# A change to a kernel

A Trainium2 kernel in raw Bass. Each change is traced through the code before it is run; then its result is given, and at the end why.

## The inputs

From the reference program:

~~~python
kernel_name = 'mk_macaron_d1_jaxref_r8_e6e42c'
~~~

The reference program's inputs, by name, type and shape:

~~~text
L0_attn_x: float32 [32, 256, 128]
L0_attn_norm_w: float32 [128]
L0_attn_in_proj_w: float32 [512, 128]
L0_attn_conv_w: float32 [256, 1, 4]
L0_attn_conv_b: float32 [256]
L0_attn_x_proj_w: float32 [160, 256]
L0_attn_dt_proj_w: float32 [256, 128]
L0_attn_dt_proj_b: float32 [256]
L0_attn_A_log: float32 [256, 16]
L0_attn_D_param: float32 [256]
L0_attn_out_proj_w: float32 [128, 256]
L0_ffn_Wg: float32 [128, 8]
L0_ffn_bg: float32 [8]
L0_ffn_W1: float32 [8, 128, 128]
L0_ffn_b1: float32 [8, 128]
L0_ffn_W2: float32 [8, 128, 128]
L0_ffn_b2: float32 [8, 128]
~~~

## The kernel

This version passes the check below. Parts that the changes do not touch are left out, as marked.

~~~python
from contextlib import ExitStack
import concourse.bass as bass
import numpy as np
from concourse import mybir
F32 = mybir.dt.float32
BF16 = mybir.dt.bfloat16
ALU = mybir.AluOpType
ACT = mybir.ActivationFunctionType
AX_X = mybir.AxisListType.X
P = 128
H = 128
L = 256
NTOK = 32 * L
CH = 2 * L
NB = CH // L
J = CH // P
NCH = NTOK // CH
DI = 256
HF = DI // P
N = 16
SLOTS = N
K = 4
R = 128
E = 8
BIG = 1.0e30
LN_EPS, RMS_EPS = 1e-5, 1e-6
FIRST, LAST = -3, NCH + 1
LOOP0, LOOP1 = 2, NCH - 4
G_SEQ = [("ln_p", 1, 1), ("out", 0, -1), ("x1", 1, 1), ("x0", 0, 1), ("z0", 0, 1), ("z1", 1, 1),
         ("dtx", 0, 1), ("bc", 1, 1), ("y_f1", 0, 2), ("dt0", 0, 1), ("dt1", 1, 1), ("y_f2", 0, -2),
         ("ln_f1", 1, 3), ("ln_f2", 0, -1), ("gate_f1", 1, 3), ("gate_f2", 0, -1),
         ("oh_f1", 1, 3), ("oh_f2", 0, -1)]
G_AT = {name: (bank, off) for name, bank, off in G_SEQ}
UNITS = [0, 2, 1, 2, 2, 2, 2, 1, 1, 2, 1, 0, 0, 0, 0, 0]
UNITS[8] += 2 * E - sum(UNITS)
FRONT = {0: 3, 1: -1}
EXPERT = {0: 2, 1: -2}
def g_uses(i, name):
    bank = G_AT[name][0]
    n = sum(0 <= k + off < NCH for k in range(FIRST, i) for _, b, off in G_SEQ if b == bank)
    for other, b, off in G_SEQ:
        if other == name:
            return n
        n += b == bank and 0 <= i + off < NCH
G_EACH = [sum(b == bank for _, b, _ in G_SEQ) for bank in range(2)]
class Iteration:
    def __init__(self, i0, turn=None):
        self.i0, self.turn = i0, turn
    def value(self, at_i0, each):
        return at_i0 if self.turn is None else at_i0 + 2 * each * self.turn
    def has(self, off):
        return 0 <= self.i0 + off < NCH
    def wait(self, eng, sem, off, each, k):
        n = each * (self.i0 + off) + k
        if n > 0:
            eng.wait_ge(sem, self.value(n, each))
    def wait_full(self, eng, g_full, name):
        bank = G_AT[name][0]
        eng.wait_ge(g_full[bank], self.value(g_uses(self.i0, name) + 1, G_EACH[bank]))
    def wait_read(self, eng, g_free, name):
        bank = G_AT[name][0]
        eng.wait_ge(g_free[bank], self.value(g_uses(self.i0, name) + 1, G_EACH[bank]))
    def wait_free(self, eng, g_free, name):
        bank, n = G_AT[name][0], g_uses(self.i0, name)
        if n > 0:
            eng.wait_ge(g_free[bank], self.value(n, G_EACH[bank]))
    def tiles(self, off, j=0, n=J):
        return bass.ds(self.value(J * (self.i0 + off) + j, J), n)
def schedule(eng, body):
    for i in range(FIRST, LOOP0):
        body(Iteration(i))
    with eng.Fori(0, (LOOP1 - LOOP0) // 2) as turn:
        body(Iteration(LOOP0, turn))
        body(Iteration(LOOP0 + 1, turn))
    for i in range(LOOP0 + (LOOP1 - LOOP0) // 2 * 2, LAST + 1):
        body(Iteration(i))
def slot_units(s):
    at = sum(UNITS[:s])
    return [(u // E, u % E) for u in range(at, at + UNITS[s])]
def macaron_kernel(nc, x, winT, wxT, wdtT, woT, norm_w, conv_w, conv_b, dt_b, a_log, d_param,
                   wg, bg, w1, b1, w2, b2, ident, rank, pick, diag, block, out):
    with ExitStack() as ctx:
        def sb(name, shape, dt=F32):
            return ctx.enter_context(nc.sbuf_tensor(name, shape, dt))
        def psum(name, shape):
            return ctx.enter_context(nc.psum_tensor(name, shape, F32))
        def sem(name):
            return ctx.enter_context(nc.semaphore(name))
        X = sb("X", [P, NCH * J, H])
        Win = sb("Win", [P, 2 * DI])
# ... lines 91 to 97 left out
        Bdt = sb("Bdt", [P, HF])
        A = sb("A", [P, HF, N])
        D = sb("D", [P, HF])
# ... lines 101 to 103 left out
        W2 = sb("W2", [P, E, H])
        b_part = sb("b_part", [3 * E, 2, P], BF16)
        Lm = sb("Lm", [3 * E, E, P], BF16)
        Id = sb("Id", [P, P])
        Idb = sb("Idb", [P, P], BF16)
        Rank = sb("Rank", [P, J * E])
        Pick = sb("Pick", [3 * 2 * N, 2 * N, P], BF16)
        ticket = sb("ticket", [P, 2])
        eps = sb("eps", [P, 2, J])
        half = sb("half", [P, 2 * J])
        stat = sb("stat", [P, 3, J, 6])
        mv = sb("mv", [P, 3, J, 2])
        vt = sb("vt", [P, 3, J])
# ... lines 117 to 120 left out
        xrT = sb("xrT", [P, CH])
# ... lines 122 to 131 left out
        T3 = sb("T3", [3 * 2 * N, 2, CH], BF16)
        sp = sb("sp", [P, HF, CH])
        dt = sb("dt", [P, HF, NB, L])
        dtx = sb("dtx", [P, 2, HF, CH])
        dA = sb("dA", [P, N, HF, NB, L])
        hb = sb("hb", [P, 4, HF, CH])
        pair = sb("pair", [P, 2, HF, CH])
        y2 = sb("y2", [P, HF, CH])
        set_buf = [hb[0:3 * E, k].rearrange("p h t -> p (h t)") for k in range(3)]
        Diag = set_buf[0].rearrange("p (e i) -> p e i", e=E)
        Block = set_buf[1].rearrange("p (e i) -> p e i", e=E)
        b_raw = set_buf[2][:, 0:2 * P].rearrange("p (n i) -> p n i", n=2)
        b_rest = set_buf[2][:, 2 * P:4 * P].rearrange("p (n i) -> p n i", n=2)
# ... lines 145 to 148 left out
        G = [psum(f"G{b}", [P, CH]) for b in range(2)]
        PH = psum("PH", [P, CH])
        PY = psum("PY", [P, CH])
        PB = psum("PB", [P, CH])
        PC = psum("PC", [P, CH])
        Y = psum("Y", [P, HF, CH])
# ... lines 155 to 162 left out
        g_full = [sem(f"g{b}_full") for b in range(2)]
        g_free = [sem(f"g{b}_free") for b in range(2)]
# ... lines 165 to 181 left out
        relu = sem("relu")
# ... lines 183 to 185 left out
        decay = sem("decay")
        b_full = sem("b_full")
        c_full = sem("c_full")
        bx = sem("bx")
        scan = sem("scan")
        prod = sem("prod")
        paired = sem("paired")
        summed = sem("summed")
        yd = sem("yd")
        gated = sem("gated")
        loads = [(Win[:, :], winT), (Wx[:, :, :], wxT[:, 0:R].rearrange("(k p) m -> p k m", p=P)),
                 *[(Wbc[:, :, 2 * N * r:2 * N * (r + 1)], wxT[:, R:R + 2 * N].rearrange("(k p) m -> p k m", p=P))
                   for r in range(3)],
                 (Wdt[:, :], wdtT), (Wo[:, :, :], woT.rearrange("(k p) m -> p k m", p=P)),
                 (Wn[:, :], norm_w), (Wc[:, :, :], conv_w.rearrange("(k p) m -> p k m", p=P)),
                 (Bc[:, :], conv_b), (Bdt[:, :], dt_b),
                 (A[:, :, :], a_log.rearrange("(k p) m -> p k m", p=P)), (D[:, :], d_param),
                 (Wg[:, :], wg), (Bg[:, :], bg),
                 (W1[:, :, :], w1.rearrange("e h i -> h e i")), (W2[:, :, :], w2.rearrange("e i h -> i e h")),
                 *[(b_raw[E * r:E * (r + 1), n, :], b) for r in range(3) for n, b in enumerate((b1, b2))],
                 (Diag[:, :, :], diag), (Block[:, :, :], block), (Id[:, :], ident),
                 (Rank[:, :], rank), (Pick[:, :, :], pick)]
        N_ZERO = 7
        N_SET = 8
        blk = ctx.enter_context(nc.Block())
        @blk.sync
        def _(sp_):
            for dst, src in loads:
                sp_.dma_start(dst, src).then_inc(weights_in, 16)
            xd = x.rearrange("(t p) h -> p t h", p=P)
            od = out.rearrange("(t p) h -> p t h", p=P)
# ... lines 217 to 226 left out
        def _(pe):
            pe.wait_ge(set_up, N_SET)
            pe.wait_ge(weights_in, 16 * len(loads))
            def transposes(it, name, src):
                b = G_AT[name][0]
                it.wait_free(pe, g_free, name)
                for j in range(J):
                    last = nc.tensor.transpose(G[b][:, P * j:P * (j + 1)], src(j), Id[:, :])
                last.then_inc(g_full[b], 1)
            def product(it, name, rows, terms, wait=True):
                b = G_AT[name][0]
                it.wait_free(pe, g_free, name)
                for k, (lhsT, rhs) in enumerate(terms):
                    last = nc.tensor.matmul(G[b][0:rows, :], lhsT, rhs, start=k == 0, stop=k == len(terms) - 1)
                last.then_inc(g_full[b], 1)
# ... lines 242 to 255 left out
            def second_product(it, w, e):
                off = EXPERT[w]
                it.wait(pe, gelu[w], off, E, e + 1)
                if e == 0:
                    if w == 0:
                        it.wait(pe, y_copied[1], -3, 1, 1)
                    elif it.i0 + 2 < NCH:
                        it.wait(pe, y_copied[0], 2, 1, 1)
                    else:
                        pe.wait_ge(y_copied[0], NCH)
                    nc.tensor.matmul(PY[:, :], b_part[:, 1, :], ohT[:, w, :], start=True, stop=False)
                nc.tensor.matmul(PY[:, :], W2[:, e, :], hs[:, e % 2, :], start=False, stop=e == E - 1) \
                    .then_inc(w2_done[w], 1)
            def y_transposes(it, w):
                it.wait(pe, y_copied[w], EXPERT[w], 1, 1)
                transposes(it, f"y_f{w + 1}", lambda j: yT[:, P * j:P * (j + 1)])
            def broadcast_b(it, off, n):
                c = (it.i0 + off) % 2
                if n == 0:
                    it.wait(pe, t_ready, off, 1, 1)
                it.wait(pe, bx, off, N, n)
                nc.tensor.matmul(PB[:, :], Pick[:, n, :], T3[:, c, :], start=True, stop=True).then_inc(b_full, 1)
            def broadcast_c(it, n):
                it.wait(pe, prod, 0, N, n)
                nc.tensor.matmul(PC[:, :], Pick[:, N + n, :], T3[:, it.i0 % 2, :], start=True, stop=True) \
                    .then_inc(c_full, 1)
            def sum_pair(it, off, q):
                if q == 0:
                    it.wait(pe, yd, off, HF, 0)
                it.wait(pe, paired, off, N // 2, q + 1)
                for h in range(HF):
                    last = nc.tensor.matmul(Y[:, h, :], Id[:, :], pair[:, q % 2, h, :],
                                            start=q == 0, stop=q == N // 2 - 1)
                last.then_inc(summed, 1)
            def body(it):
                waiting = []
                for s in range(SLOTS):
                    if it.has(0):
                        broadcast_c(it, s)
# ... lines 295 to 298 left out
                    for w, e in slot_units(s):
                        if it.has(EXPERT[w]):
                            first_product(it, w, e)
                            waiting.append((w, e))
                        while len(waiting) > 1:
                            second_product(it, *waiting.pop(0))
                    if not slot_units(s) or (0, E - 1) in waiting and not it.has(EXPERT[1]):
                        while waiting:
                            second_product(it, *waiting.pop(0))
                    if s == 1 and it.has(-1):
                        sum_pair(it, -1, N // 2 - 1)
                    if s % 2 and s > 1 and it.has(0):
                        sum_pair(it, 0, (s - 3) // 2)
                    c = (it.i0 + 1) % 2
                    if s == 2 and it.has(1):
                        it.wait(pe, rms_normed, 1, 1, 1)
                        transposes(it, "ln_p", lambda j: xr[:, j, :])
                    if s == 3 and it.has(-1):
                        it.wait(pe, gated, -1, 1, 1)
                        it.wait_free(pe, g_free, "out")
                        for j in range(J):
                            for h in range(HF):
                                last = nc.tensor.matmul(G[0][:, P * j:P * (j + 1)], y2[:, h, P * j:P * (j + 1)],
                                                        Wo[:, h, :], start=h == 0, stop=h == HF - 1)
                        last.then_inc(g_full[0], 1)
                    if s == 3 and it.has(1):
                        it.wait_read(pe, g_free, "ln_p")
                        product(it, "x1", P, [(Win[:, P:2 * P], xrT[:, :])])
                    if s == 4 and it.has(1):
                        product(it, "x0", P, [(Win[:, 0:P], xrT[:, :])])
                    if s == 5 and it.has(1):
                        product(it, "z0", P, [(Win[:, 2 * P:3 * P], xrT[:, :])])
                        product(it, "z1", P, [(Win[:, 3 * P:4 * P], xrT[:, :])])
                    if s == 8 and it.has(1):
                        it.wait(pe, silu_x, 1, 1, 1)
                        xsc = xs[:, c].rearrange("p h b l -> p h (b l)")
                        product(it, "dtx", P, [(Wx[:, h, :], xsc[:, h, :]) for h in range(HF)])
                        product(it, "bc", 3 * 2 * N, [(Wbc[:, h, :], xsc[:, h, :]) for h in range(HF)])
                    if s == 9 and it.has(2):
                        y_transposes(it, 0)
                    if s == 9 and it.has(1):
                        it.wait_read(pe, g_free, "dtx")
                        for h in range(HF):
                            product(it, f"dt{h}", P, [(Wdt[:, P * h:P * (h + 1)], dxs[:, :])])
                    if s == 11 and it.has(-2):
                        y_transposes(it, 1)
                    for w in range(2):
                        if s == 12 and it.has(FRONT[w]):
                            it.wait(pe, normed[w], FRONT[w], 1, 1)
                            transposes(it, f"ln_f{w + 1}", lambda j: xn[:, w, j, :])
                    for w in range(2):
                        if s == 13 and it.has(FRONT[w]):
                            name = f"gate_f{w + 1}"
                            b = G_AT[name][0]
                            it.wait_read(pe, g_free, f"ln_f{w + 1}")
                            for j in range(J):
                                last = nc.tensor.matmul(G[b][:, E * j:E * (j + 1)], xnT[:, w, P * j:P * (j + 1)],
                                                        Wg[:, :], start=True, stop=True)
                            last.then_inc(g_full[b], 1)
                    for w in range(2):
                        if s == 15 and it.has(FRONT[w]):
# ... lines 360 to 369 left out
        def _(act):
# ... lines 371 to 374 left out
            def copy_out(it, name, dst, rows=P):
                b = G_AT[name][0]
                it.wait_full(act, g_full, name)
                nc.scalar.copy(dst, G[b][0:rows, :]).then_inc(g_free[b], 1)
            def y_copy(it, w):
                off = EXPERT[w]
                it.wait(act, w2_done[w], off, E, E)
                if w == 1 and it.has(2):
                    it.wait_full(act, g_full, "y_f1")
                if w == 0 and it.has(-3):
                    Iteration(it.i0 - 1, it.turn).wait_full(act, g_full, "y_f2")
                if w == 1 and not it.has(2) and it.has(-3):
                    Iteration(it.i0 - 1, it.turn).wait_full(act, g_full, "y_f2")
                if w == 0 and not it.has(-3) and it.has(1):
                    Iteration(it.i0 - 1, it.turn).wait_full(act, g_full, "y_f1")
                nc.scalar.copy(yT[:, :], PY[:, :]).then_inc(y_copied[w], 1)
            def decays(it, states):
                for n in states:
                    it.wait(act, scan, 0, N, n + 1)
                    for h in range(HF):
                        nc.scalar.activation(dA[:, n, h, :, 1:L], dt[:, h, :, 1:L], ACT.Exp,
                                             scale=A[:, h, n:n + 1]).then_inc(decay, 1)
            def body(it):
                c = (it.i0 + 1) % 2
                for s in range(SLOTS):
                    for w, e in slot_units(s):
                        if it.has(EXPERT[w]):
                            if e >= 2:
                                it.wait(act, w2_done[w], EXPERT[w], E, e - 1)
                            it.wait(act, pre_act[w], EXPERT[w], E, e + 1)
                            nc.scalar.activation(hs[:, e % 2, :], PH[:, :], ACT.Gelu).then_inc(gelu[w], 1)
                            if w == 1 and e == 1 and it.has(EXPERT[0]):
# ... lines 407 to 411 left out
                    if it.has(1) and s in (3, 4):
                        h = 4 - s
                        b = h
                        it.wait(act, conv, 1, 2 * (K - 1), 0)
                        it.wait(act, yd, -1, HF, HF)
                        it.wait_full(act, g_full, f"x{h}")
                        src = G[b][:, :].rearrange("p (b l) -> p b l", b=NB)
                        nc.scalar.copy(xp[:, h, :, K - 1:K - 1 + L], src)
                        nc.scalar.activation(xs[:, c, h], src, ACT.Identity, scale=Wc[:, h, K - 1:K],
                                             bias=Bc[:, h:h + 1]).then_inc(g_free[b], 1)
                    if s == 7 and it.has(1):
                        it.wait(act, gated, -1, 1, 1)
                        for h in range(HF):
                            it.wait_full(act, g_full, f"z{h}")
                            nc.scalar.activation(zs[:, c, h, :], G[h][:, :], ACT.Silu).then_inc(g_free[h], 1)
                        it.wait(act, conv, 1, 2 * (K - 1), 2 * (K - 1))
                        nc.scalar.activation(xs[:, c], xs[:, c], ACT.Silu).then_inc(silu_x, 1)
                    if s == 8 and it.has(1):
                        if it.has(-1):
                            it.wait_full(act, g_full, "out")
                        copy_out(it, "dtx", dxs[:, :])
                        it.wait(act, prod, -1, N, N)
                        it.wait_full(act, g_full, "bc")
                        nc.scalar.copy(T3[:, c, :], G[1][0:3 * 2 * N, :]).then_inc(t_part, 1)
                        it.wait_read(act, g_free, "bc")
                        nc.scalar.copy(T3[0:2 * 2 * N, c, :], t_rest[0:2 * 2 * N, :]).then_inc(t_part, 1)
                    if s == 10 and it.has(1):
                        it.wait(act, residual, 1, 1, 1)
                        for h in range(HF):
                            it.wait(act, relu, 1, HF, h + 1)
                            nc.scalar.activation(sp[:, h, :], G[h][:, :], ACT.Abs, bias=Bdt[:, h:h + 1]) \
                                .then_inc(g_free[h], 1)
                    if s == 11 and it.has(EXPERT[1]):
                        y_copy(it, 1)
                    if s == 11 and it.has(1):
                        for h in range(HF):
                            it.wait_read(act, g_free, f"dt{h}")
                        nc.scalar.activation(sp[:, :, :], sp[:, :, :], ACT.Exp, scale=-1.0).then_inc(soft, 1)
                        it.wait(act, soft, 1, 2, 1)
                        nc.scalar.activation(sp[:, :, :], sp[:, :, :], ACT.Ln, bias=1.0).then_inc(soft, 1)
                    for w in range(2):
                        if s == 12 and it.has(FRONT[w]):
                            copy_out(it, f"ln_f{w + 1}", xnT[:, w, :])
                    if s == 13 and it.has(1):
                        it.wait(act, dt_ready, 1, 1, 1)
                    if it.has(1) and s >= 13:
                        decays(it, {13: range(0, 5), 14: range(5, 10), 15: range(10, N)}[s])
            schedule(act, body)
        @blk.vector
        def _(dve):
# ... lines 462 to 486 left out
            def norm_stats(it, w, off):
                if w == 0:
                    dve.wait_ge(set_up, N_SET)
                    it.wait(dve, x_in, off, 16, 16)
                for j in range(J):
                    last = nc.vector.bn_stats(stat[:, w, j, :], X[:, it.tiles(off, j, 1), :])
                last.then_inc(stats[w], 1)
                it.wait(dve, stats[w], off, 1, 1)
                it.wait(dve, scale_ready[w], off, 1, 0)
                nc.vector.tensor_copy(ticket[:, 1:2], ticket[:, 0:1])
                for j in range(J):
                    last = nc.vector.bn_aggr(mv[:, w, j, :], stat[:, w, j, :])
                last.then_inc(moments[w], 1)
            def normalize(it, w, off, dst, scale, done):
                for j in range(J):
                    last = nc.vector.tensor_scalar(dst[:, j:j + 1, :], X[:, it.tiles(off, j, 1), :],
                                                   mv[:, w, j, 0:1], scale[:, j:j + 1], ALU.subtract, ALU.mult)
                last.then_inc(done, 1)
            def state_bx(it, off, n):
                c = (it.i0 + off) % 2
                if n == 0:
                    it.wait(dve, dtx_ready, off, 1, 1)
                it.wait(dve, b_full, off, N, n + 1)
                it.wait(dve, paired, off, N // 2, (n - 4) // 2 + 1)
                nc.vector.tensor_tensor(hb[:, n % 4], dtx[:, c], PB[:, None, :].broadcast_to([P, HF, CH]),
                                        ALU.mult).then_inc(bx, 1)
            def state_scan(it, n):
                it.wait(dve, decay, 0, HF * N, HF * (n + 1))
                it.wait(dve, bx, 0, N, n + 1)
                h = hb[:, n % 4].rearrange("p h t -> p (h t)")
                nc.vector.tensor_tensor_scan(h, dA[:, n].rearrange("p h b l -> p (h b l)"), h, 0.0,
                                             ALU.mult, ALU.add).then_inc(scan, 1)
            def state_prod(it, n):
                it.wait(dve, c_full, 0, N, n + 1)
                it.wait(dve, scan, 0, N, n + 1)
                nc.vector.tensor_tensor(hb[:, n % 4], hb[:, n % 4], PC[:, None, :].broadcast_to([P, HF, CH]),
                                        ALU.mult).then_inc(prod, 1)
            def convolve(it, k):
                c = (it.i0 + 1) % 2
                for h in (1, 0):
                    if k == 0:
                        it.wait_read(dve, g_free, f"x{h}")
                    else:
                        it.wait(dve, conv, 1, 2 * (K - 1), 2 * k - h)
                    nc.vector.scalar_tensor_tensor(xs[:, c, h], xp[:, h, :, k:k + L], Wc[:, h, k:k + 1],
                                                   xs[:, c, h], ALU.mult, ALU.add).then_inc(conv, 1)
            def one_hot(it, w):
                off, name = FRONT[w], f"gate_f{w + 1}"
                b = G_AT[name][0]
                it.wait_full(dve, g_full, name)
                nc.vector.tensor_tensor(lg[:, w].rearrange("p j e -> p (j e)"), G[b][:, 0:J * E], Bg[:, :],
                                        ALU.add).then_inc(g_free[b], 1)
# ... lines 539 to 552 left out
            def one_hot_out(it, w):
                name = f"oh_f{w + 1}"
                b = G_AT[name][0]
                it.wait_full(dve, g_full, name)
                nc.vector.tensor_copy(ohT[:, w, :], Gb[b][0:3 * E, 0:CH]).then_inc(g_free[b], 1)
            def add_to_x(it, name, off, scale):
                b = G_AT[name][0]
                it.wait_full(dve, g_full, name)
                xc = X[:, it.tiles(off), :]
                nc.vector.scalar_tensor_tensor(xc, G[b][:, :].rearrange("p (j h) -> p j h", j=J), scale, xc,
                                               ALU.mult, ALU.add).then_inc(g_free[b], 1)
            def body(it):
                c = (it.i0 + 1) % 2
                for s in range(SLOTS):
# ... lines 567 to 571 left out
                    if s == 0 and it.has(1):
                        dve.wait_ge(set_up, N_SET)
                        Iteration(it.i0 - 1, it.turn).wait_read(dve, g_free, "y_f1")
                        norm_stats(it, 2, 1)
                    if s == 1 and it.has(1):
                        it.wait(dve, scale_ready[2], 1, 1, 1)
                        normalize(it, 2, 1, xr, rms[:, 1], rms_normed)
                        normalize(it, 2, 1, xn_p, rstd[:, 2], normed[2])
                    if s == 2 and it.has(-1):
                        it.wait(dve, summed, -1, N // 2, N // 2)
                        cc = (it.i0 - 1) % 2
                        for h in range(HF):
                            nc.vector.scalar_tensor_tensor(
                                y2[:, h, :], xs[:, cc, h].rearrange("p b l -> p (b l)"), D[:, h:h + 1], Y[:, h, :],
                                ALU.mult, ALU.add).then_inc(yd, 1)
                    if s == 4 and it.has(-1):
                        it.wait(dve, residual, -1, 1, 1)
                        add_to_x(it, "out", -1, 1.0)
                    if s in (5, 6) and it.has(1):
                        for k in {5: (0, 1), 6: (2,)}[s]:
                            convolve(it, k)
                    if s == 8 and it.has(1):
                        it.wait(dve, t_part, 1, 2, 1)
                        nc.vector.tensor_tensor(t_rest[:, :], G[1][0:3 * 2 * N, :], T3[:, c, :],
                                                ALU.subtract).then_inc(g_free[1], 1)
                        it.wait(dve, t_part, 1, 2, 2)
                        nc.vector.tensor_tensor(T3[0:2 * N, c, :], t_rest[0:2 * N, :], T3[0:2 * N, c, :],
                                                ALU.subtract).then_inc(t_ready, 1)
                    if s == 9 and it.has(2):
                        add_to_x(it, "y_f1", 2, 0.5)
                    if s == 9 and it.has(3):
                        norm_stats(it, 0, 3)
                    if s == 10 and it.has(1):
                        it.wait(dve, decay, 0, HF * N, HF * N)
                        for h in range(HF):
                            it.wait_full(dve, g_full, f"dt{h}")
                            nc.vector.tensor_scalar(dt[:, h].rearrange("p b l -> p (b l)"), G[h][:, :],
                                                    Bdt[:, h:h + 1], 0.0, ALU.add, ALU.max).then_inc(relu, 1)
                    if s == 10 and it.has(-1):
                        dve.wait_ge(set_up, N_SET)
                        it.wait_read(dve, g_free, "out")
                        norm_stats(it, 1, -1)
                    if s == 11:
                        for w in range(2):
                            if it.has(FRONT[w]):
                                it.wait(dve, scale_ready[w], FRONT[w], 1, 1)
                                normalize(it, w, FRONT[w], xn[:, w], rstd[:, w], normed[w])
                    if s == 12 and it.has(-2):
                        b = G_AT["y_f2"][0]
                        it.wait_full(dve, g_full, "y_f2")
                        add_to_x(it, "y_f2", -2, 0.5)
                    if s == 13 and it.has(-2):
                        it.wait_read(dve, g_free, "y_f2")
                        dve.sem_inc(x_final, 1)
                    if s == 14:
                        for w in range(2):
                            if it.has(FRONT[w]):
                                one_hot(it, w)
# ... lines 630 to 637 left out
        def _(pool):
            pool.wait_ge(zeroed, N_ZERO)
            def inverse_root(it, w, off):
                m = 5 if w == 2 else 1
                it.wait(pool, moments[w], off, 1, 1)
                nc.gpsimd.tensor_tensor(vt[:, w, :], mv[:, w, :, 1], eps[:, 0], ALU.add).then_inc(pool_ln[w], 1)
                it.wait(pool, pool_ln[w], off, m, 1)
                it.wait(pool, normed[w], off, 1, 0)
                last = nc.gpsimd.tensor_tensor(rstd[:, w, :], vt[:, w, :], half[:, 0:J], ALU.pow)
                if w < 2:
                    last.then_inc(scale_ready[w], 1)
                    return
                last.then_inc(pool_ln[w], 1)
                it.wait(pool, pool_ln[w], off, m, 2)
                nc.gpsimd.tensor_tensor(vt[:, w, :], rstd[:, w, :], rstd[:, w, :], ALU.mult).then_inc(pool_ln[w], 1)
                it.wait(pool, pool_ln[w], off, m, 3)
                nc.gpsimd.tensor_tensor(vt[:, w, :], vt[:, w, :], mv[:, w, :, 1], ALU.mult).then_inc(pool_ln[w], 1)
                it.wait(pool, pool_ln[w], off, m, 4)
                nc.gpsimd.tensor_tensor(vt[:, w, :], vt[:, w, :], eps[:, 1], ALU.add).then_inc(pool_ln[w], 1)
                it.wait(pool, pool_ln[w], off, m, 5)
                nc.gpsimd.tensor_tensor(rms[:, 0], vt[:, w, :], half[:, 0:J], ALU.pow).then_inc(rms_root, 1)
                it.wait(pool, rms_root, off, 1, 1)
                nc.gpsimd.tensor_tensor(rms[:, 1], rms[:, 0], rstd[:, w, :], ALU.mult).then_inc(scale_ready[w], 1)
            def add_pair(it, off, q):
                it.wait(pool, prod, off, N, 2 * q + 2)
                it.wait(pool, summed, off, N // 2, q - 1)
                a = 2 * q % 4
                nc.gpsimd.tensor_tensor(pair[:, q % 2], hb[:, a], hb[:, a + 1], ALU.add).then_inc(paired, 1)
            def body(it):
                c = (it.i0 + 1) % 2
                for s in range(SLOTS):
                    if s == 0 and it.has(-1):
                        add_pair(it, -1, N // 2 - 1)
                    if s % 2 == 0 and s > 0 and it.has(0):
                        add_pair(it, 0, s // 2 - 1)
                    if s == 0 and it.has(1):
                        inverse_root(it, 2, 1)
                    if s == 1 and it.has(1):
                        it.wait(pool, normed[2], 1, 1, 1)
                        xc = X[:, it.tiles(1), :]
                        nc.gpsimd.tensor_tensor(xc, xc, xn_p, ALU.add).then_inc(residual, 1)
                    if s == 2 and it.has(-1):
                        cc = (it.i0 - 1) % 2
                        it.wait(pool, yd, -1, HF, HF)
                        nc.gpsimd.tensor_tensor(y2[:, :, :], y2[:, :, :], zs[:, cc], ALU.mult).then_inc(gated, 1)
                    if s == 9 and it.has(3):
                        inverse_root(it, 0, 3)
                    if s == 10 and it.has(-1):
                        inverse_root(it, 1, -1)
                    if s == 12 and it.has(1):
                        it.wait(pool, soft, 1, 2, 2)
                        d = dt[:, :, :, :].rearrange("p h b l -> p h (b l)")
                        nc.gpsimd.tensor_tensor(d, d, sp[:, :, :], ALU.add).then_inc(dt_ready, 1)
                        it.wait(pool, dt_ready, 1, 1, 1)
                        it.wait(pool, bx, -1, N, N)
                        nc.gpsimd.tensor_tensor(dtx[:, c], d, xs[:, c].rearrange("p h b l -> p h (b l)"),
                                                ALU.mult).then_inc(dtx_ready, 1)
            rms_root = ctx.enter_context(nc.semaphore("rms_root"))
            schedule(pool, body)
def kernel(**inputs):
# ... lines 698 to 700 left out
    v = {k: np.asarray(a) for k, a in inputs.items()}
    flat = np.ascontiguousarray
    x = v["L0_attn_x"]
    def halves(a):
        return flat(a.reshape(HF, P).T)
    rank = np.tile(np.arange(E, 0, -1, dtype=np.float32), (P, J))
    pick = np.zeros((3, 2 * N, 2 * N, P), _ml.bfloat16)
    diag = np.zeros((3, E, E, P), np.float32)
    block = np.zeros((3, E, E, P), np.float32)
    for n in range(2 * N):
        pick[:, n, n, :] = 1.0
    for e in range(E):
        diag[:, e, e, :] = 1.0
        block[2, e, :, :] = -BIG
        block[2, e, e, :] = 0.0
    arrays = {
        "x": flat(x.reshape(NTOK, H)),
# ... lines 718 to 721 left out
        "dt_b": halves(v["L0_attn_dt_proj_b"]), "a_log": flat(v["L0_attn_A_log"]),
        "d_param": halves(v["L0_attn_D_param"]),
        "wg": flat(v["L0_ffn_Wg"]), "bg": flat(np.tile(v["L0_ffn_bg"], (P, J))),
        "w1": flat(v["L0_ffn_W1"]), "b1": flat(v["L0_ffn_b1"]),
        "w2": flat(v["L0_ffn_W2"]), "b2": flat(v["L0_ffn_b2"]),
        "ident": np.eye(P, dtype=np.float32), "rank": rank,
        "pick": pick.reshape(3 * 2 * N, 2 * N, P), "diag": diag.reshape(3 * E, E, P),
        "block": block.reshape(3 * E, E, P),
    }
    nc = _bacc.Bacc("TRN2", target_bir_lowering=False, num_devices=1)
    args = [nc.dram_tensor(f"in_{k}", a.shape, mybir.dt.from_np(a.dtype), kind="ExternalInput").ap()
            for k, a in arrays.items()]
    out = nc.dram_tensor("out_0", (NTOK, H), F32, kind="ExternalOutput").ap()
# ... lines 735 to 738 left out
~~~

## The check

Each version is built for the chip and then run in the instruction-level simulator with its race detector on. The run must end, and the outputs must be finite and agree with the reference within bounds. A version can fail by a data race, a semaphore race, a deadlock, NaN or inf, wrong values, a read of memory that it has not written, or a refusal by the build. The simulator fills memory that was never written with NaN and refuses most reads of bytes that still belong to an earlier tile.

## Change 1, to the kernel above

~~~diff
--- before.py
+++ after.py
@@ -26,13 +26,15 @@
 LN_EPS, RMS_EPS = 1e-5, 1e-6
 FIRST, LAST = -3, NCH + 1
 LOOP0, LOOP1 = 2, NCH - 4
-G_SEQ = [("ln_p", 1, 1), ("out", 0, -1), ("x1", 1, 1), ("x0", 0, 1), ("z0", 0, 1), ("z1", 1, 1),
+G_SEQ = [("ln_p", 1, 1), ("x1", 1, 1), ("x0", 0, 1), ("out", 0, -1), ("z0", 0, 1), ("z1", 1, 1),
          ("dtx", 0, 1), ("bc", 1, 1), ("y_f1", 0, 2), ("dt0", 0, 1), ("dt1", 1, 1), ("y_f2", 0, -2),
          ("ln_f1", 1, 3), ("ln_f2", 0, -1), ("gate_f1", 1, 3), ("gate_f2", 0, -1),
          ("oh_f1", 1, 3), ("oh_f2", 0, -1)]
 G_AT = {name: (bank, off) for name, bank, off in G_SEQ}
-UNITS = [0, 2, 1, 2, 2, 2, 2, 1, 1, 2, 1, 0, 0, 0, 0, 0]
-UNITS[8] += 2 * E - sum(UNITS)
+UNITS = [0, 1, 2, 2, 1, 2, 1, 2, 1, 1, 2, 1, 0, 0, 0, 0]
+assert sum(UNITS) == 2 * E
+POOL_C = (0, 2, 4, 6, 8, 10, 12, 14)
+Q = 4
 FRONT = {0: 3, 1: -1}
 EXPERT = {0: 2, 1: -2}
 def g_uses(i, name):
@@ -74,6 +76,9 @@
         body(Iteration(LOOP0 + 1, turn))
     for i in range(LOOP0 + (LOOP1 - LOOP0) // 2 * 2, LAST + 1):
         body(Iteration(i))
+def on_pool(n):
+    return sum(m in POOL_C for m in range(n))
+NP, NV = on_pool(N), N - on_pool(N)
 def slot_units(s):
     at = sum(UNITS[:s])
     return [(u // E, u % E) for u in range(at, at + UNITS[s])]
@@ -107,7 +112,7 @@
         Id = sb("Id", [P, P])
         Idb = sb("Idb", [P, P], BF16)
         Rank = sb("Rank", [P, J * E])
-        Pick = sb("Pick", [3 * 2 * N, 2 * N, P], BF16)
+        Pick = sb("Pick", [3 * 2 * N, 2 * N], BF16)
         ticket = sb("ticket", [P, 2])
         eps = sb("eps", [P, 2, J])
         half = sb("half", [P, 2 * J])
@@ -135,7 +140,8 @@
         dtx = sb("dtx", [P, 2, HF, CH])
         dA = sb("dA", [P, N, HF, NB, L])
         hb = sb("hb", [P, 4, HF, CH])
-        pair = sb("pair", [P, 2, HF, CH])
+        pair = sb("pair", [P, 3, HF, CH])
+        cs = sb("cs", [P, 2, CH])
         y2 = sb("y2", [P, HF, CH])
         set_buf = [hb[0:3 * E, k].rearrange("p h t -> p (h t)") for k in range(3)]
         Diag = set_buf[0].rearrange("p (e i) -> p e i", e=E)
@@ -189,7 +195,10 @@
         bx = sem("bx")
         scan = sem("scan")
         prod = sem("prod")
+        prod_p = sem("prod_p")
+        c_copied = sem("c_copied")
         paired = sem("paired")
+        added = sem("added")
         summed = sem("summed")
         yd = sem("yd")
         gated = sem("gated")
@@ -204,7 +213,7 @@
                  (W1[:, :, :], w1.rearrange("e h i -> h e i")), (W2[:, :, :], w2.rearrange("e i h -> i e h")),
                  *[(b_raw[E * r:E * (r + 1), n, :], b) for r in range(3) for n, b in enumerate((b1, b2))],
                  (Diag[:, :, :], diag), (Block[:, :, :], block), (Id[:, :], ident),
-                 (Rank[:, :], rank), (Pick[:, :, :], pick)]
+                 (Rank[:, :], rank), (Pick[:, :], pick)]
         N_ZERO = 7
         N_SET = 8
         blk = ctx.enter_context(nc.Block())
@@ -274,18 +283,21 @@
                 if n == 0:
                     it.wait(pe, t_ready, off, 1, 1)
                 it.wait(pe, bx, off, N, n)
-                nc.tensor.matmul(PB[:, :], Pick[:, n, :], T3[:, c, :], start=True, stop=True).then_inc(b_full, 1)
+                nc.tensor.matmul(PB[:, :], Pick[:, n:n + 1].broadcast_to([3 * 2 * N, P]), T3[:, c, :], start=True, stop=True).then_inc(b_full, 1)
             def broadcast_c(it, n):
-                it.wait(pe, prod, 0, N, n)
-                nc.tensor.matmul(PC[:, :], Pick[:, N + n, :], T3[:, it.i0 % 2, :], start=True, stop=True) \
+                if (n - 1) % N in POOL_C:
+                    it.wait(pe, c_copied, 0, NP, on_pool(n))
+                else:
+                    it.wait(pe, prod, 0, NV, n - on_pool(n))
+                nc.tensor.matmul(PC[:, :], Pick[:, N + n:N + n + 1].broadcast_to([3 * 2 * N, P]), T3[:, it.i0 % 2, :], start=True, stop=True) \
                     .then_inc(c_full, 1)
-            def sum_pair(it, off, q):
+            def sum_states(it, off, q):
                 if q == 0:
                     it.wait(pe, yd, off, HF, 0)
-                it.wait(pe, paired, off, N // 2, q + 1)
+                it.wait(pe, added, off, N // Q, q + 1)
                 for h in range(HF):
                     last = nc.tensor.matmul(Y[:, h, :], Id[:, :], pair[:, q % 2, h, :],
-                                            start=q == 0, stop=q == N // 2 - 1)
+                                            start=q == 0, stop=q == N // Q - 1)
                 last.then_inc(summed, 1)
             def body(it):
                 waiting = []
@@ -305,15 +317,20 @@
                     if not slot_units(s) or (0, E - 1) in waiting and not it.has(EXPERT[1]):
                         while waiting:
                             second_product(it, *waiting.pop(0))
-                    if s == 1 and it.has(-1):
-                        sum_pair(it, -1, N // 2 - 1)
-                    if s % 2 and s > 1 and it.has(0):
-                        sum_pair(it, 0, (s - 3) // 2)
+                    if s == 2 and it.has(-1):
+                        sum_states(it, -1, N // Q - 1)
+                    if s % Q == 2 and s > Q and it.has(0):
+                        sum_states(it, 0, s // Q - 1)
                     c = (it.i0 + 1) % 2
                     if s == 2 and it.has(1):
                         it.wait(pe, rms_normed, 1, 1, 1)
                         transposes(it, "ln_p", lambda j: xr[:, j, :])
-                    if s == 3 and it.has(-1):
+                    if s == 3 and it.has(1):
+                        it.wait_read(pe, g_free, "ln_p")
+                        product(it, "x1", P, [(Win[:, P:2 * P], xrT[:, :])])
+                    if s == 4 and it.has(1):
+                        product(it, "x0", P, [(Win[:, 0:P], xrT[:, :])])
+                    if s == 5 and it.has(-1):
                         it.wait(pe, gated, -1, 1, 1)
                         it.wait_free(pe, g_free, "out")
                         for j in range(J):
@@ -321,12 +338,7 @@
                                 last = nc.tensor.matmul(G[0][:, P * j:P * (j + 1)], y2[:, h, P * j:P * (j + 1)],
                                                         Wo[:, h, :], start=h == 0, stop=h == HF - 1)
                         last.then_inc(g_full[0], 1)
-                    if s == 3 and it.has(1):
-                        it.wait_read(pe, g_free, "ln_p")
-                        product(it, "x1", P, [(Win[:, P:2 * P], xrT[:, :])])
-                    if s == 4 and it.has(1):
-                        product(it, "x0", P, [(Win[:, 0:P], xrT[:, :])])
-                    if s == 5 and it.has(1):
+                    if s == 6 and it.has(1):
                         product(it, "z0", P, [(Win[:, 2 * P:3 * P], xrT[:, :])])
                         product(it, "z1", P, [(Win[:, 3 * P:4 * P], xrT[:, :])])
                     if s == 8 and it.has(1):
@@ -340,7 +352,7 @@
                         it.wait_read(pe, g_free, "dtx")
                         for h in range(HF):
                             product(it, f"dt{h}", P, [(Wdt[:, P * h:P * (h + 1)], dxs[:, :])])
-                    if s == 11 and it.has(-2):
+                    if s == 12 and it.has(-2):
                         y_transposes(it, 1)
                     for w in range(2):
                         if s == 12 and it.has(FRONT[w]):
@@ -397,6 +409,11 @@
             def body(it):
                 c = (it.i0 + 1) % 2
                 for s in range(SLOTS):
+                    if s in POOL_C and it.has(0):
+                        k = on_pool(s)
+                        it.wait(act, c_full, 0, N, s + 1)
+                        it.wait(act, prod_p, 0, NP, k - 1)
+                        nc.scalar.copy(cs[:, k % 2, :], PC[:, :]).then_inc(c_copied, 1)
                     for w, e in slot_units(s):
                         if it.has(EXPERT[w]):
                             if e >= 2:
@@ -430,7 +447,7 @@
                         if it.has(-1):
                             it.wait_full(act, g_full, "out")
                         copy_out(it, "dtx", dxs[:, :])
-                        it.wait(act, prod, -1, N, N)
+                        it.wait(act, prod, -1, NV, NV)
                         it.wait_full(act, g_full, "bc")
                         nc.scalar.copy(T3[:, c, :], G[1][0:3 * 2 * N, :]).then_inc(t_part, 1)
                         it.wait_read(act, g_free, "bc")
@@ -438,10 +455,12 @@
                     if s == 10 and it.has(1):
                         it.wait(act, residual, 1, 1, 1)
                         for h in range(HF):
-                            it.wait(act, relu, 1, HF, h + 1)
+                            it.wait_full(act, g_full, f"dt{h}")
+                            nc.scalar.activation(dt[:, h].rearrange("p b l -> p (b l)"), G[h][:, :], ACT.Relu,
+                                                 bias=Bdt[:, h:h + 1]).then_inc(relu, 1)
                             nc.scalar.activation(sp[:, h, :], G[h][:, :], ACT.Abs, bias=Bdt[:, h:h + 1]) \
                                 .then_inc(g_free[h], 1)
-                    if s == 11 and it.has(EXPERT[1]):
+                    if s == 12 and it.has(EXPERT[1]):
                         y_copy(it, 1)
                     if s == 11 and it.has(1):
                         for h in range(HF):
@@ -517,6 +536,8 @@
                 nc.vector.tensor_tensor_scan(h, dA[:, n].rearrange("p h b l -> p (h b l)"), h, 0.0,
                                              ALU.mult, ALU.add).then_inc(scan, 1)
             def state_prod(it, n):
+                if n in POOL_C:
+                    return
                 it.wait(dve, c_full, 0, N, n + 1)
                 it.wait(dve, scan, 0, N, n + 1)
                 nc.vector.tensor_tensor(hb[:, n % 4], hb[:, n % 4], PC[:, None, :].broadcast_to([P, HF, CH]),
@@ -577,18 +598,18 @@
                         it.wait(dve, scale_ready[2], 1, 1, 1)
                         normalize(it, 2, 1, xr, rms[:, 1], rms_normed)
                         normalize(it, 2, 1, xn_p, rstd[:, 2], normed[2])
-                    if s == 2 and it.has(-1):
-                        it.wait(dve, summed, -1, N // 2, N // 2)
+                    if s == 3 and it.has(-1):
+                        it.wait(dve, summed, -1, N // Q, N // Q)
                         cc = (it.i0 - 1) % 2
                         for h in range(HF):
                             nc.vector.scalar_tensor_tensor(
                                 y2[:, h, :], xs[:, cc, h].rearrange("p b l -> p (b l)"), D[:, h:h + 1], Y[:, h, :],
                                 ALU.mult, ALU.add).then_inc(yd, 1)
-                    if s == 4 and it.has(-1):
+                    if s == 6 and it.has(-1):
                         it.wait(dve, residual, -1, 1, 1)
                         add_to_x(it, "out", -1, 1.0)
-                    if s in (5, 6) and it.has(1):
-                        for k in {5: (0, 1), 6: (2,)}[s]:
+                    if s in (4, 5) and it.has(1):
+                        for k in {4: (0,), 5: (1, 2)}[s]:
                             convolve(it, k)
                     if s == 8 and it.has(1):
                         it.wait(dve, t_part, 1, 2, 1)
@@ -601,12 +622,6 @@
                         add_to_x(it, "y_f1", 2, 0.5)
                     if s == 9 and it.has(3):
                         norm_stats(it, 0, 3)
-                    if s == 10 and it.has(1):
-                        it.wait(dve, decay, 0, HF * N, HF * N)
-                        for h in range(HF):
-                            it.wait_full(dve, g_full, f"dt{h}")
-                            nc.vector.tensor_scalar(dt[:, h].rearrange("p b l -> p (b l)"), G[h][:, :],
-                                                    Bdt[:, h:h + 1], 0.0, ALU.add, ALU.max).then_inc(relu, 1)
                     if s == 10 and it.has(-1):
                         dve.wait_ge(set_up, N_SET)
                         it.wait_read(dve, g_free, "out")
@@ -616,11 +631,11 @@
                             if it.has(FRONT[w]):
                                 it.wait(dve, scale_ready[w], FRONT[w], 1, 1)
                                 normalize(it, w, FRONT[w], xn[:, w], rstd[:, w], normed[w])
-                    if s == 12 and it.has(-2):
+                    if s == 13 and it.has(-2):
                         b = G_AT["y_f2"][0]
                         it.wait_full(dve, g_full, "y_f2")
                         add_to_x(it, "y_f2", -2, 0.5)
-                    if s == 13 and it.has(-2):
+                    if s == 14 and it.has(-2):
                         it.wait_read(dve, g_free, "y_f2")
                         dve.sem_inc(x_final, 1)
                     if s == 14:
@@ -658,25 +673,42 @@
                 nc.gpsimd.tensor_tensor(rms[:, 0], vt[:, w, :], half[:, 0:J], ALU.pow).then_inc(rms_root, 1)
                 it.wait(pool, rms_root, off, 1, 1)
                 nc.gpsimd.tensor_tensor(rms[:, 1], rms[:, 0], rstd[:, w, :], ALU.mult).then_inc(scale_ready[w], 1)
+            def product_c(it, n):
+                k = on_pool(n)
+                it.wait(pool, scan, 0, N, n + 1)
+                it.wait(pool, c_copied, 0, NP, k + 1)
+                nc.gpsimd.tensor_tensor(hb[:, n % 4], hb[:, n % 4], cs[:, k % 2, None, :].broadcast_to([P, HF, CH]),
+                                        ALU.mult).then_inc(prod_p, 1)
             def add_pair(it, off, q):
-                it.wait(pool, prod, off, N, 2 * q + 2)
-                it.wait(pool, summed, off, N // 2, q - 1)
+                dst = 2 if q % 2 else q // 2 % 2
+                it.wait(pool, prod, off, NV, 2 * q + 2 - on_pool(2 * q + 2))
+                it.wait(pool, prod_p, off, NP, on_pool(2 * q + 2))
+                if q % 2 == 0:
+                    it.wait(pool, summed, off, N // Q, q // 2 - 1)
                 a = 2 * q % 4
-                nc.gpsimd.tensor_tensor(pair[:, q % 2], hb[:, a], hb[:, a + 1], ALU.add).then_inc(paired, 1)
+                nc.gpsimd.tensor_tensor(pair[:, dst], hb[:, a], hb[:, a + 1], ALU.add).then_inc(paired, 1)
+            def add_four(it, off, q):
+                it.wait(pool, paired, off, N // 2, 2 * q + 2)
+                nc.gpsimd.tensor_tensor(pair[:, q % 2], pair[:, q % 2], pair[:, 2], ALU.add).then_inc(added, 1)
             def body(it):
                 c = (it.i0 + 1) % 2
                 for s in range(SLOTS):
                     if s == 0 and it.has(-1):
                         add_pair(it, -1, N // 2 - 1)
+                        add_four(it, -1, N // Q - 1)
                     if s % 2 == 0 and s > 0 and it.has(0):
                         add_pair(it, 0, s // 2 - 1)
+                        if s % Q == 0:
+                            add_four(it, 0, s // Q - 1)
+                    if s in POOL_C and it.has(0):
+                        product_c(it, s)
                     if s == 0 and it.has(1):
                         inverse_root(it, 2, 1)
                     if s == 1 and it.has(1):
                         it.wait(pool, normed[2], 1, 1, 1)
                         xc = X[:, it.tiles(1), :]
                         nc.gpsimd.tensor_tensor(xc, xc, xn_p, ALU.add).then_inc(residual, 1)
-                    if s == 2 and it.has(-1):
+                    if s == 3 and it.has(-1):
                         cc = (it.i0 - 1) % 2
                         it.wait(pool, yd, -1, HF, HF)
                         nc.gpsimd.tensor_tensor(y2[:, :, :], y2[:, :, :], zs[:, cc], ALU.mult).then_inc(gated, 1)
@@ -704,11 +736,11 @@
     def halves(a):
         return flat(a.reshape(HF, P).T)
     rank = np.tile(np.arange(E, 0, -1, dtype=np.float32), (P, J))
-    pick = np.zeros((3, 2 * N, 2 * N, P), _ml.bfloat16)
+    pick = np.zeros((3, 2 * N, 2 * N), _ml.bfloat16)
     diag = np.zeros((3, E, E, P), np.float32)
     block = np.zeros((3, E, E, P), np.float32)
     for n in range(2 * N):
-        pick[:, n, n, :] = 1.0
+        pick[:, n, n] = 1.0
     for e in range(E):
         diag[:, e, e, :] = 1.0
         block[2, e, :, :] = -BIG
@@ -725,7 +757,7 @@
         "w1": flat(v["L0_ffn_W1"]), "b1": flat(v["L0_ffn_b1"]),
         "w2": flat(v["L0_ffn_W2"]), "b2": flat(v["L0_ffn_b2"]),
         "ident": np.eye(P, dtype=np.float32), "rank": rank,
-        "pick": pick.reshape(3 * 2 * N, 2 * N, P), "diag": diag.reshape(3 * E, E, P),
+        "pick": pick.reshape(3 * 2 * N, 2 * N), "diag": diag.reshape(3 * E, E, P),
         "block": block.reshape(3 * E, E, P),
     }
     nc = _bacc.Bacc("TRN2", target_bir_lowering=False, num_devices=1)
~~~

### Trace

1. The diff, hunk by hunk:
- `G_SEQ`: "out" (bank 0) moves behind x1 and x0. `UNITS` becomes `[0,1,2,2,1,2,1,2,1,1,2,1,0,0,0,0]`. `POOL_C` holds the even states; `Q = 4`; `NP = NV = 8`.
- `Pick` shrinks to `[96, 32]` and is read with `broadcast_to`. `pair` gets 3 slots; `cs` is new; new semaphores are `prod_p`, `c_copied`, `added`.
- PE: `broadcast_c` waits change; `sum_states` runs every four states; "out" moves to slot 5, z0/z1 to slot 6, y_f2 transposes from slot 11 to 12.
- ACT: copies PC to `cs` for even states; Relu of dt comes here; `y_copy(it, 1)` moves to slot 12.
- DVE: even products go; y2 to slot 3, "out" add to 6, convolution to 4 and 5, dt block removed, y_f2 add from 12 to 13, `x_final` from 13 to 14.
- Pool: `product_c`, `add_four`; gating to slot 3.
- Host: `pick` loses its last axis.

2. Space and operands. Old Pick is 32·128·2 = 8192 bytes per partition, new 64. `pair` adds 4096 and `cs` 4096, so growth is 64 bytes. Pool reads `cs` and `hb`, both SBUF; PC is read only by ACT and DVE. The stationary operand steps 0 along its columns with partitions still in dim 0; the Trainium skill's TensorE page gives a column-step range for fast weight load that includes 0. Nothing printed refuses it.

3. PC: does each broadcast wait for the previous reader? n = 1 waits `c_copied` 8i + 1, ACT's copy of state 0. n = 2 waits `prod` 8i + 1, DVE's product of state 1. n = 15 waits `c_copied` 8i + 8. n = 0 waits `prod` 8i, all odd products before. Closed by `if (n - 1) % N in POOL_C`.

4. `cs` slots: copy k waits `prod_p` 8i + k − 1, so product k − 2 has finished with slot k % 2. `product_c` waits `c_copied` 8i + k + 1 and `scan` n + 1. Writer and reader are ordered.

5. `pair` slots. q = 0 goes to 0, q = 1 to 2, `add_four(0)` waits `paired` 2 and writes 0. q = 2 goes to 1 and waits `summed` 4i, covering the last use of slot 1. q = 4 waits 4i + 1. q = 0 waits 4i − 1, which covers the previous tile's third group. Slot 2 is rewritten by q = 3 after `prod_p` 8i + 4, incremented by a Pool product behind `add_four(0)`; each partition stays on one core. PE reads after `added`. `hb` reuse still waits `paired`, whose count per tile is still 8.

6. Does T3 lose protection because `prod` now counts 8? ACT waits `prod, -1, NV, NV`, so state 15's odd product is done, hence all its broadcasts on PE's ordered stream. It closes.

7. ACT now writes `dt`, with the old `decay` wait gone. The decays that read `dt` are earlier on ACT, which the Trainium skill's PSUM page calls strict FIFO, so the `c_copied` increments of ACT's later copies cover them, and by slot 10 ACT has waited `c_full` from PE broadcasts that follow PE's waits for those `c_copied` counts. Pool's read for dtx is covered: at slot 10 ACT has waited `prod_p` 8i + 4, behind scans, `bx` and `dtx_ready`. Pool reads dt after `soft`, which follows Relu on ACT. One `g_free` per dt use remains, on Abs. No race here.

8. Does PE issue order match `G_SEQ`? Bank 0: x0 at 4, out at 5, z0 at 6, dtx at 8, y_f1 and dt0 at 9, y_f2 then ln_f2 at 12. Bank 1: ln_p, x1, z1, bc, dt1, ln_f1. Counts agree.

9. Early slots for cycles. Pool slot 0 does the last pair, `add_four`, state 0's product, then `inverse_root`. PE slot 2 sums, DVE slot 3 makes y2, Pool slot 3 gates, PE slot 5 issues "out" after ACT read x0 at slot 4. DVE slot 6 reads "out", which frees bank 0 for z0 in PE slot 6. DVE's wait is on an earlier PE slot, so this chain goes forward.

10. Experts: cumulative units put (1,7) at slot 11. It remains in `waiting` and is drained in slot 12, since `UNITS[12]` is 0. ACT's gelu for it is in slot 11, and `y_copy(it, 1)` in slot 12, so the y_f2 transposes in PE slot 12 are reachable.

11. What frees bank 0 behind them? Still in PE slot 12, `transposes(it, f"ln_f{w + 1}", ...)` for w = 1 calls `it.wait_free(pe, g_free, "ln_f2")`, and y_f2 is the use directly ahead in bank 0. Its only reader is `add_to_x(it, "y_f2", -2, 0.5)`, now under `if s == 13 and it.has(-2)`. So PE slot 12 waits for DVE slot 13. Before the change that add was in DVE slot 12.

12. Can DVE reach that add without PE slot 13? At i = 2 both `has(-2)` and `has(-1)` hold. State 13 is odd, so `state_prod` stays on DVE and waits `c_full` 16i + 14. The fourteenth increment is `broadcast_c(it, 13)`, called at the head of PE slot 13, behind the blocked ln_f2. If DVE runs product 13 ahead of the add, the cycle is closed: PE waits `g_free[0]`, DVE waits `c_full`.

13. The DVE calls of `state_bx`, `state_scan` and `state_prod` are in lines left out, so their exact place is not shown. `state_prod` has no tile offset, so state 15 belongs to its own tile's iteration; that suits call n = s. The gap in front of `if s == 0` is where the state work would fit. A `state_bx` there would likewise need its `b_full`; if its broadcast is also in PE slot 13, that too blocks. A product placed at the slot's end, with B broadcasts further ahead, would escape.

14. ACT does not break the cycle: in slot 12 it goes on to `copy_out` for ln_f2 and waits for that transpose. Pool does not touch G.

15. Ranking: the new buffers and counts are ordered, and no data race was found. The one fault is the backward wait from PE slot 12 to DVE slot 13, first met at i = 2, before the loop. It depends on the left-out slot order, but the printed waits make a cycle the likelier reading. The forecast is a hang.

Verdict before the run: it deadlocks (chance of passing: 35 in 100).

### Result

The version deadlocked.

~~~text
DeadlockException: Deadlock detected!
simulate(): machine quiescent with 14 timeline(s) still parked — deadlock:
  Core 0: PE waits for ACT, ACT waits for PE.
  The program has branches, so an instruction said to be still to come may never run.
  Core 0: PE is stuck at I-997 (Matmult, kernel.py:243): g0_free (Sem109) is 26 and must be >= 27. ACT I-2834 (Activation, kernel.py:437) adds 1 on each pass of its loop, and ACT is stuck in that loop at I-2971; 59 more instructions would add to it.
  Core 0: ACT is stuck at I-2971 (TensorCopy, kernel.py:390): g0_full (Sem107) is 27 and must be >= 28. PE I-778 (Matmult, kernel.py:249) adds 1 on each pass of its loop, and PE is stuck in that loop at I-997; 59 more instructions would add to it.
  Core 0: DVE is stuck at I-4889 (RegisterAlu, just before kernel.py:530): b_full (Sem147) is 46 and must be >= 47. PE I-681 (Matmult, kernel.py:286) adds 1 on each pass of its loop, and PE is stuck in that loop at I-997; 94 more instructions would add to
~~~

## Trying a fix

Steps 11 to 14 found this. Bank 0's use 27 is y_f2 at i = 2: PE needs `g0_free` 27 for ln_f2, and ACT needs its 28th fill. DVE needs `b_full` 47, state 14 of tile 2, before slot 13's add. That add must precede PE's next broadcasts: slot 12.

~~~diff
--- before.py
+++ after.py
@@ -632,5 +632,5 @@
                                 it.wait(dve, scale_ready[w], FRONT[w], 1, 1)
                                 normalize(it, w, FRONT[w], xn[:, w], rstd[:, w], normed[w])
-                    if s == 13 and it.has(-2):
+                    if s == 12 and it.has(-2):
                         b = G_AT["y_f2"][0]
                         it.wait_full(dve, g_full, "y_f2")
~~~

The add then needs only y_f2, which PE has already filled, and frees use 27 for ln_f2, as in the passing version. The y_f2 transposes and copy stay in slot 12, and `x_final` stays in slot 14. No count or space changes. That state 14's `state_bx` comes after the add is likely, since the old slot 12 add passed. The remaining risk is a fault in later or final iterations, which the hang hid. Chance of passing: 88 in 100.

The patched version passed the check.

The run confirms that the add in slot 12 ends the hang and that no later fault shows in this check; the patched version was not run on a chip. The patch cures the cycle and gives up only the add's move to slot 13. The forecast's place for `state_bx` is a reading of left-out lines, marked likely. Moving the ln_f2 transposes on PE and their ACT copy later is another place to mend, untested.

## Why change 1 failed

Each engine's stream stops at an unmet wait, so a read that frees a bank has to come before any wait that the bank's next producer can satisfy only past its own wait for that read. The rule follows from the code and the message. Before the change, the add in DVE slot 12 kept it. ACT is only a bystander: the message names ACT I-2834 because it also adds to `g0_free`, but the missing 27th increment is that of DVE's y_f2 add, and ACT itself waits for the blocked ln_f2 transposes. The Trainium skill's debugging page lists unsatisfiable semaphore waits as a cause of hangs, so a chip would likely hang too (not run).

The trace in hindsight. Steps 11 and 12 decided it: PE slot 12 needs the y_f2 add that had moved to DVE slot 13. Step 15 is false in "first met at i = 2, before the loop": `LOOP0` is 2, so i = 2 is the loop's first body, and the message says that PE is stuck in a loop.

Step 12 gave the blocking wait conditionally, as `c_full`; the message shows DVE at `b_full`, the alternative that step 13 raised. Both rested on left-out slot placement. The patched version keeps the transposes in PE slot 12 and the `x_final` step in DVE slot 14, and passes, so with these in place it is enough to move the add back.

To carry over. When a reader of a shared buffer moves later in its engine's stream, check whether the producer of the buffer's next use waits for that read, and whether the reader's engine meets, before the read, a wait that can be met only by work behind the blocked producer.
